# A change to a kernel

A Trainium2 kernel in raw Bass. Each change is traced through the code before it is run; then its result is given, and at the end why.

## The inputs

The reference program's inputs, by name, type and shape:

~~~text
x: float32 [1250, 512]
src: int32 [41250]
dst: int32 [41250]
L0_gnn_W1: float32 [512, 1024]
L0_gnn_att_src1: float32 [8, 128]
L0_gnn_att_dst1: float32 [8, 128]
L0_gnn_b1: float32 [1024]
L0_gnn_W2: float32 [1024, 512]
L0_gnn_att_src2: float32 [8, 64]
L0_gnn_att_dst2: float32 [8, 64]
L0_gnn_b2: float32 [512]
L1_gnn_Wq: float32 [2, 512, 512]
L1_gnn_bq: float32 [2, 512]
L1_gnn_Wk: float32 [2, 512, 512]
L1_gnn_Wv: float32 [2, 512, 512]
L1_gnn_Wo: float32 [2, 512, 512]
L1_gnn_bo: float32 [2, 512]
L1_gnn_W1: float32 [2, 256, 512]
L1_gnn_b1: float32 [2, 256]
L1_gnn_W2: float32 [2, 512, 256]
L1_gnn_b2: float32 [2, 512]
L1_gnn_g1: float32 [2, 512]
L1_gnn_beta1: float32 [2, 512]
L1_gnn_g2: float32 [2, 512]
L1_gnn_beta2: float32 [2, 512]
L1_gnn_ln_g: float32 [512]
L1_gnn_ln_b: float32 [512]
~~~

## The kernel

This version passes the check below. Parts that the changes do not touch are left out, as marked.

~~~python
import itertools
import math
from contextlib import ExitStack, contextmanager
import concourse.bass as bass
from concourse import mybir
ALU = mybir.AluOpType
ACT = mybir.ActivationFunctionType
AX_X = mybir.AxisListType.X
F32 = mybir.dt.float32
F32R = mybir.dt.float32r
F16 = mybir.dt.float16
BF16 = mybir.dt.bfloat16
I32 = mybir.dt.int32
BANK = 512
# ... lines 15 to 21 left out
def pieces(width):
    return [(a, min(BANK, width - a)) for a in range(0, width, BANK)]
# ... lines 24 to 30 left out
        self.item, self.slot, self.turn, self.total = item, slot, turn, total
# ... lines 32 to 50 left out
def wait_item(eng, sem, step, ago=0):
# ... lines 52 to 63 left out
        self.N, self.D = x.shape
        self.P = divisor(self.N)
        self.T = self.N // self.P
        self.H = 8
        self.E = src.shape[0]
        self.chunks = self.E // self.P
        self.ctx = ExitStack()
    def sb(self, name, shape, dt=F32):
        return self.ctx.enter_context(self.nc.sbuf_tensor(name, shape, dt))
    def sem(self, name):
        self.stage_sems.append(self.nc.alloc_semaphore(name))
        return self.stage_sems[-1]
    @contextmanager
    def stage(self, name):
        self.stage_sems = []
# ... lines 79 to 85 left out
    def dram(self, name, shape, dt=F32):
        return self.nc.dram_tensor(name, shape, dt, kind="Internal").ap()
def stage_front(k, ends, x_cols, w, w_turned, atts, x_sb, gat, a_src_rows, log_rows):
    nc, P, T, N, E, H = k.nc, k.P, k.T, k.N, k.E, k.H
    G, R, W, RING, SUMS = k.groups, k.reach, k.span, 40, 3
# ... lines 91 to 96 left out
    CH = M // H
# ... lines 98 to 104 left out
    ROWS = G + 1
# ... lines 106 to 111 left out
        cut = lo + RING - lo % RING
# ... lines 113 to 116 left out
        def sb(what, shape, dt=F32):
# ... lines 118 to 122 left out
        x_high = gat.at("x1_high", [128, 2, K, P], F32R, gat.ROWS + 8 * K * M)
        x_low = gat.at("x1_low", [128, 2, K, P], F32R, gat.ROWS + 8 * K * M + 8 * K * P)
# ... lines 125 to 139 left out
        att = sb("att", [CH, 2, H])
# ... lines 141 to 150 left out
        turned = [k.sem(f"turned{i}_fr") for i in range(2)]
# ... lines 152 to 195 left out
            def turn(g):
                t, at = g // per_tile, g % per_tile
                dsts = P // per_tile
                sp.wait_ge(group_saved, g + 1)
                sp.dma_start(k.log_counts[at * dsts:(at + 1) * dsts, t].rearrange("d (i j) -> d i j", j=W),
                             counts[:, t % 2, at]).then_inc(turned[t % 2], 16)
# ... lines 202 to 312 left out
            def lower_w(c):
                dve.wait_ge(w_high_done, c + 1)
                dve.tensor_tensor(w_low[:, c], w_rows[:, c], w_high[:, c].bitcast(F32), ALU.subtract).then_inc(w_low_done, 1)
# ... lines 316 to 411 left out
            def cut_w(c):
                act.wait_ge(w_loaded[c], 16)
                act.copy(w_high[:, c], w_rows[:, c]).then_inc(w_high_done, 1)
# ... lines 415 to 513 left out
def stage_count_all(k):
    nc, P, T, N = k.nc, k.P, k.T, k.N
    name = "count_all"
    R = divisor(k.chunks, 8)
# ... lines 518 to 597 left out
    nc, P, T, N = k.nc, k.P, k.T, k.N
    with k.stage("stage_logs") as ctx:
        logs = ctx.enter_context(nc.sbuf_tensor("logs", [P, 2, N], F32))
# ... lines 601 to 666 left out
class GatBuffers:
    def __init__(self, k, ctx, hidden):
        nc, P, T, N, D, H = k.nc, k.P, k.T, k.N, k.D, k.H
# ... lines 670 to 673 left out
        self.HALF = T * BANK * 4
        sizes = (2 * self.HALF, 2 * self.HALF, self.padded(16 * N))
        places = [nc.sbuf_base + (-nc.sbuf_base) % 32]
        for size in sizes:
            places.append(places[-1] + size)
        ctx.enter_context(nc.sbuf_tensor("gat_room", [128, sum(sizes) // 4], F32))
        self.HIDDEN, self.ROWS, self.PAIR = places[:3]
# ... lines 681 to 683 left out
        self.rows = self.at("rows1", [P, T, hidden], F32, self.ROWS)
        self.pair = self.at("a_pair", [128, 2, 2, N], F32, self.PAIR)
# ... lines 686 to 690 left out
    def at(self, name, shape, dt, place):
        return self.nc.alloc_sbuf_tensor_at(name, shape, dt, offset=place)
def stage_gat(k, gat, w2, bias1, atts, bias2, x, a_src_rows, log_rows, turned_w, next_w, next_source):
    nc, P, T, N, D, H = k.nc, k.P, k.T, k.N, k.D, k.H
    LAYERS = 2
    PER = H * T
    UNITS = LAYERS * PER
    PROBS, KEPT = 4, 3
    HALF = BANK // 2
    K = w2.shape[0] // 128
    NEXT = D // 128
    FREE_HEADS = 4
    CUT_AT = 56
    A = gat.EARLY
# ... lines 705 to 711 left out
    CH = (gat.hidden // H, w2.shape[1] // H)
    with k.stage("stage_gat") as ctx:
        def sb(what, shape, dt=F32):
            return ctx.enter_context(nc.sbuf_tensor(f"{what}_gat", shape, dt))
        work = nc.sbuf_base + (-nc.sbuf_base) % 32
        room = PROBS * N + KEPT * T * P
        sb("room", [128, room])
        slot = gat.padded(4 * K * P)
        probs = gat.at("probs_gat", [P, PROBS, N], F32, work)
        probs_t = gat.at("probs_t_gat", [P, KEPT, T, P], F32, work + 4 * PROBS * N)
        y_slots = [gat.at(f"y{i}_gat", [128, K, P], F32, work + i * gat.padded(8 * N)) for i in range(2)]
        x_low = [gat.at(f"x_low{i}_gat", [128, K, P], F32R, work + i * gat.padded(8 * N)) for i in range(2)]
        x_high = [gat.at(f"x_high{i}_gat", [128, K, P], F32R, work + i * gat.padded(8 * N) + slot) for i in range(2)]
# ... lines 725 to 737 left out
        neg_max, sums, sums_safe, inverse = (sb(what, [P, COLUMNS]) for what in ("neg_max", "sums", "sums_safe", "inverse"))
# ... lines 739 to 754 left out
        ramp_done, masked, exp_done, sum_safe, inverted, probs_turned, probs_saved, summed, final_done = (
            k.sem(f"{what}_gat") for what in ("ramp_done", "masked", "exp_done", "sum_safe", "inverted", "probs_turned",
                                              "probs_saved", "summed", "final_done"))
        bias_loaded, att_loaded, logs_stored, rows_loaded, a_stored = (
            k.sem(f"{what}_gat") for what in ("bias_loaded", "att_loaded", "logs_stored", "rows_loaded", "a_stored"))
# ... lines 760 to 786 left out
        def turned(u):
            at = (u % 2) * 3 * BANK
            return k.psum[0:P, at:at + T // 2 * HALF].rearrange("p (b c) -> p b c", c=HALF)[:, :, 0:2 * P]
        def out_bank(u):
            at = (6 + u % 2) * BANK
            return k.psum[0:P, at:at + CH[u // PER]]
# ... lines 793 to 852 left out
            def turn(u):
                pe.wait_ge(exp_done, u + 1)
                if u >= 2:
                    pe.wait_ge(probs_saved, u - 1)
                for i in range(T):
                    block_t = pe.transpose(turned(u)[:, i // 2, (i % 2) * P:(i % 2 + 1) * P],
                                           probs[:, u % PROBS, i * P:(i + 1) * P], k.ident[0:P, 0:P])
                block_t.then_inc(probs_turned, 1)
            def weigh(u):
                _, head, _ = place(u)
                pe.wait_ge(probs_saved, u + 1)
                if u >= 2:
                    pe.wait_ge(final_done, u - 1)
                for i in range(T):
                    rows = gat.h1[0:P, head // 4, i, head % 4 * CH[0]:(head % 4 + 1) * CH[0]]
                    total = pe.matmul(out_bank(u), probs_t_slot(u)[:, i], rows, start=i == 0, stop=i == T - 1)
                total.then_inc(summed, 1)
# ... lines 870 to 949 left out
            def exponential(u):
                act.wait_ge(masked, u + 1)
                act.activation(probs[:, u % PROBS], probs[:, u % PROBS], ACT.Exp, scale=-1.0, bias=neg_max[:, column(u)],
                               accum_out=sums[:, column(u)]).then_inc(exp_done, 1)
            def save_turned(u):
                act.wait_ge(probs_turned, u + 1)
                if u == PER:
                    act.wait_ge(a_stored, 32)
                if PER > u >= KEPT:
                    act.wait_ge(summed, u - KEPT + 1)
                if u >= PER + KEPT2:
                    act.wait_ge(summed, PER + pairs_before(u - KEPT2) + 1)
                act.copy(probs_t_slot(u).rearrange("p (b c) n -> p b (c n)", c=2), turned(u)).then_inc(probs_saved, 1)
# ... lines 963 to 982 left out
            def cut_w(c):
                if c % 2 == 0:
                    act.wait_ge(w_loaded[c // 2], 16)
                act.copy(w_high[:, c], w_rows[:, c]).then_inc(w_high_done, 1)
# ... lines 987 to 1082 left out
        def _(dve):
# ... lines 1084 to 1099 left out
            def mask(u):
                t = place(u)[2]
                dve.wait_ge(ramp_done, u + 1)
                dve.tensor_tensor_reduce(probs[:, u % PROBS], probs[:, u % PROBS], k.log_counts[:, t],
                                         -1.0, -FLOOR, ALU.add, ALU.min, neg_max[:, column(u)]).then_inc(masked, 1)
            def safe(u):
                dve.wait_ge(exp_done, u + 1)
                dve.tensor_scalar(sums_safe[:, column(u)], sums[:, column(u)], TINY, None, ALU.add).then_inc(sum_safe, 1)
# ... lines 1108 to 1150 left out
            def lower_w(c):
                dve.wait_ge(w_high_done, c + 1)
                dve.tensor_tensor(w_low[:, c], w_rows[:, c], w_high[:, c].bitcast(F32), ALU.subtract).then_inc(w_low_done, 1)
# ... lines 1154 to 1206 left out
class LayerBuffers:
    def __init__(self, k, ctx, gat, base, hidden):
        nc, P, T, N, D, H = k.nc, k.P, k.T, k.N, k.D, k.H
        C, W, CH = D // 128, 2 * P, D // H
        F = hidden // 128
# ... lines 1212 to 1232 stand in the diff
    def at(self, name, shape, dt, place):
        return self.nc.alloc_sbuf_tensor_at(name, shape, dt, offset=place)
    def halves(self, name, ins, outs, place):
        high = self.at(f"{name}_high", [128, ins, outs], F32R, place)
        low = self.at(f"{name}_low", [128, ins, outs], F32R, place + 4 * ins * outs)
        rows = self.at(f"{name}_rows", [128, ins, outs], F32, place + 4 * ins * outs)
        return rows, high, low
def three_passes(pe, out, x_high, x_low, w_high, w_low, first, last):
# ... lines 1241 to 1247 stand in the diff
    W, CHUNKS = 2 * P, T // 2
    SCALE = float(CH) ** -0.5
    closing = k.layer == 0
    A = gat.EARLY
    LATE = range(A, T)
    def sb(what, shape, dt=F32):
        return ctx.enter_context(nc.sbuf_tensor(f"{what}_qkv{k.layer}", shape, dt))
    def at(what, shape, dt, place):
# ... lines 1256 to 1273 stand in the diff
        e = at("e", [P, 2, D], F32, places.e)
        neg_max, sums, shift, logs_of = (sb(what, [P, T]) for what in ("neg_max", "sums", "shift", "logs_of"))
        stats, moments = sb("stats", [P, T - A, 6]), sb("moments", [P, T - A, 2])
        spread, deviation, inverse = (sb(what, [P, T - A]) for what in ("spread", "deviation", "inverse"))
        max_done, exp_done, logs_done, shift_done, added, stats_done, moments_done, spread_done, deviation_done, \
            inverse_done, normed, turned, cols_saved, rows_stored = (
# ... lines 1280 to 1305 stand in the diff
                sp.dma_start(weights[j][0][:, c], sources[j][c * 128:(c + 1) * 128, :]).then_inc(w_loaded[j][c], 16)
            if j == loaded:
                sp.dma_start(bias[:], bq.rearrange("(c p) -> p c", p=128), allow_slow_non_contiguous=True
                             ).then_inc(bias_loaded, 16)
        if loaded == 3:
            sp.dma_start(bias[:], bq.rearrange("(c p) -> p c", p=128), allow_slow_non_contiguous=True
                         ).then_inc(bias_loaded, 16)
        def store_rows(t):
# ... lines 1314 to 1363 stand in the diff
            if t >= 2:
                pe.wait_ge(cols_saved, t - 1)
            for c in range(C):
                block_t = pe.transpose(turn_bank(t)[:, c * P:(c + 1) * P], gat.y[:, t, c * 128:(c + 1) * 128], k.ident[0:P, 0:P])
            block_t.then_inc(turned, 1)
        def wait_weights(j, s):
            if s == 0 and j >= ready:
                pe.wait_ge(w_low_done, (j - ready + 1) * C)
        def by_columns(i, s):
            _, high, low = weights[i]
# ... lines 1374 to 1378 left out
            for o in range(C):
                for c in range(C):
                    if s == i == o == 0:
                        pe.wait_ge(low_done, c + 1)
                    total = three_passes(pe, product(i, o), x_high[:, s % 2, c], x_low[:, s % 2, c],
                                         high[:, c, o * 128:(o + 1) * 128], low[:, c, o * 128:(o + 1) * 128],
                                         c == 0, c == C - 1)
            total.then_inc((k_summed, q_summed)[i], 1)
        def by_rows(s, tiles):
            _, high, low = weights[2]
            if s >= 1:
                pe.wait_ge(v_saved, s)
            wait_weights(2, s)
            for t in tiles:
# ... lines 1393 to 1399 stand in the diff
            turn(1)
        for s in range(CHUNKS):
            by_columns(0, s)
            if closing and s == 0:
                turn(2)
# ... lines 1405 to 1418 left out
    def project_scalar(act):
        def cut_x(s):
# ... lines 1421 to 1424 left out
            for c in range(C if s == 0 else 0):
                act.copy(x_high[:, 0, c], x[:, c, nodes(0)]).then_inc(high_done, 1)
            if s > 0:
                act.copy(x_high[:, s % 2], x[:, :, nodes(s)]).then_inc(high_done, C)
        def cut_w(j):
            rows, high, _ = weights[j]
            for c in range(C):
                if j >= loaded:
                    act.wait_ge(w_loaded[j][c], 16)
# ... lines 1434 to 1442 stand in the diff
            else:
                act.wait_ge(q_low_done, s)
            act.wait_ge(q_summed, s + 1)
            for o in range(C):
# ... lines 1447 to 1462 stand in the diff
            act.copy(x[:, :, t * P:(t + 1) * P], turn_bank(t).rearrange("p (c n) -> p c n", n=P)).then_inc(cols_saved, 1)
        def exponentials():
            for i, t in enumerate(LATE):
                act.wait_ge(max_done, i + 1)
                if i >= 2:
                    act.wait_ge(exp_done, i - 1)
# ... lines 1469 to 1524 left out
    def project_vector(dve):
# ... lines 1526 to 1534 left out
        def lower_w(j):
            rows, high, low = weights[j]
            for c in range(C):
                dve.wait_ge(w_high_done, (j - ready) * C + c + 1)
                dve.tensor_tensor(low[:, c], rows[:, c], high[:, c].bitcast(F32), ALU.subtract).then_inc(w_low_done, 1)
        def scale_bias():
            dve.wait_ge(bias_loaded, 16)
# ... lines 1542 to 1556 stand in the diff
            dve.scalar_tensor_tensor(gat.y[:, t], gat.g[:, t], shift[:, t:t + 1], gat.y[:, t], ALU.add, ALU.add).then_inc(added, 1)
        def measure(t):
            dve.wait_ge(added, t - A + 1)
            dve.bn_stats(stats[:, t - A], gat.y[:, t]).then_inc(stats_done, 1)
        def measure_late():
            dve.wait_ge(logs_done, 1)
            dve.wait_ge(max_done, len(LATE))
# ... lines 1564 to 1620 left out
                cut_q(s)
                lower_x(s + 2)
        for s in range(CHUNKS - 2, CHUNKS):
# ... lines 1624 to 1685 stand in the diff
                sp.dma_start(logs[a:b, t % KEPT], log_rows[t * P + a:t * P + b, :]).then_inc(logs_loaded[t % KEPT], 16)
        def load_x(i):
            for half in range(2):
                cols = slice(half * D // 2, (half + 1) * D // 2)
                sp.wait_ge(x_stored, 32 * (2 * i + half))
                for a, b in row_parts(P):
                    sp.dma_start(x_tile[a:b], x_rows[i * P + a:i * P + b, cols]).then_inc(x_loaded, 16)
                sp.wait_ge(x_added, 2 * i + half + 1)
# ... lines 1694 to 1709 stand in the diff
                if biased:
                    load_x(t - 2)
        if biased:
            sp.wait_ge(x_stored, 64 * T)
    def attend_gpsimd(pool):
        if biased:
            pool.wait_ge(bias_loaded, 16)
        for i in range(2 * T if biased else 0):
            cols = slice(i % 2 * D // 2, (i % 2 + 1) * D // 2)
# ... lines 1719 to 1743 stand in the diff
            pe.wait_ge(piece_saved, (2 * p + 2) * PIECES)
            if p >= 1:
                pe.wait_ge(att_saved, p)
# ... lines 1747 to 1780 stand in the diff
            act.activation(probs[:, u % SLOTS], probs[:, u % SLOTS], ACT.Exp, scale=-1.0,
                           bias=neg_max[:, column(u)], accum_out=sums[:, column(u)]).then_inc(exp_done, 1)
        def save_turned(u):
            if u >= TURNED:
# ... lines 1785 to 1820 stand in the diff
            if u == 0:
                dve.wait_ge(k.first_logs_loaded, 32 * KEPT)
            if t >= KEPT and u % H == 0:
                dve.wait_ge(logs_loaded[t % KEPT], 32 * (t // KEPT))
# ... lines 1825 to 1831 stand in the diff
            dve.tensor_scalar(sums_safe[:, column(u)], sums[:, column(u)], TINY, None, ALU.add).then_inc(sum_safe, 1)
        def divide(u):
            dve.wait_ge(sum_safe, u + 1)
            dve.reciprocal(inverse[:, column(u)], sums_safe[:, column(u)]).then_inc(inverted, 1)
            dve.wait_ge(inverted, u + 1)
            dve.tensor_scalar(probs[:, u % SLOTS], probs[:, u % SLOTS], inverse[:, column(u)], None, ALU.mult
                              ).then_inc(divided, 1)
        def lower_w(i):
# ... lines 1840 to 1853 stand in the diff
        project_sync, project_tensor, project_scalar, project_vector = project_parts(k, ctx, places, *projected)
        attend_sync, attend_tensor, attend_scalar, attend_vector, attend_gpsimd = attend_parts(k, ctx, places, *attended)
        block = ctx.enter_context(k.nc.Block(f"project_attend{k.layer}"))
# ... lines 1857 to 1873 left out
def stage_tail(k, places, att, x_cols, weights, bo, b1, b2, norms, y, out, next_weights, next_sources, x_biased,
               ln_g):
    nc, P, T, N, D = k.nc, k.P, k.T, k.N, k.D
    C, F = D // 128, b1.shape[0] // 128
    W, CHUNKS = 2 * P, T // 2
    with k.stage("stage_tail") as ctx:
        def sb(what, shape, dt=F32):
            return ctx.enter_context(nc.sbuf_tensor(f"{what}_tl{k.layer}", shape, dt))
        def at(what, shape, dt, place):
            return places.at(f"{what}_tl{k.layer}", shape, dt, place)
        wo, w1, w2 = ((high, low) for _, high, low in weights)
# ... lines 1885 to 1896 left out
        closing = not next_weights
# ... lines 1898 to 1912 left out
        def nodes(s):
            return slice(s % CHUNKS * W, (s % CHUNKS + 1) * W)
# ... lines 1915 to 1921 left out
        def half(h):
# ... lines 1923 to 1945 left out
        def _(pe):
            def project(s):
                if s > 0:
                    pe.wait_ge(low_done, (s + 1) * C)
                for o in range(C):
                    if s >= 1:
                        pe.wait_ge(added, (s - 1) * C + o + 1)
                    for c in range(C):
                        if s == 0 and o == 0:
                            pe.wait_ge(low_done, c + 1)
                        total = three_passes(pe, result(o), in_high[:, s % 2, c], in_low[:, s % 2, c],
# ... lines 1957 to 1959 left out
            def widen(s):
# ... lines 1961 to 1963 left out
                for o in range(F):
                    for c in range(C):
                        total = three_passes(pe, hidden(s, o), in_high[:, s % 2, c], in_low[:, s % 2, c],
# ... lines 1967 to 2193 left out
def stage_final(k, cols, y, out):
    nc, P, T, N, D = k.nc, k.P, k.T, k.N, k.D
    C = D // 128
    W = 2 * P
    GROUPS = T // 2
    RING = 8
    with k.stage("stage_final") as ctx:
        def sb(what, shape, dt=F32):
            return ctx.enter_context(nc.sbuf_tensor(f"{what}_fin", shape, dt))
# ... lines 2203 to 2205 left out
        scaled, scaled_first, turned, gained, added, stats_done, moments_done, out_stored = (
            k.sem(f"{what}_fin") for what in ("scaled", "scaled_first", "turned", "gained", "added", "stats_done", "moments_done",
                                              "out_stored"))
# ... lines 2209 to 2221 left out
        def nodes(i):
            return slice(i * W, (i + 1) * W)
# ... lines 2224 to 2232 left out
            def turn(t):
                pe.wait_ge(scaled, t // 2 * C + C // 2)
                if t == 0:
                    pe.wait_ge(scaled_first, C // 2)
                if t >= RING:
                    pe.wait_ge(gained, t - RING + 1)
                for c in range(C):
                    block_t = pe.transpose(z_bank(t)[:, c * 128:(c + 1) * 128], cols[:, c, t * P:(t + 1) * P], k.ident[:])
                block_t.then_inc(turned, 1)
# ... lines 2242 to 2323 left out
def build(nc, **a):
    src, dst, x = a["src"], a["dst"], a["x"]
    k = Kernel(nc, x, src)
    P, T, N, D, H = k.P, k.T, k.N, k.D, k.H
    with k.ctx:
        k.psum = k.ctx.enter_context(nc.psum_tensor("banks", [128, 8 * BANK], F32))
# ... lines 2330 to 2337 left out
        feature_cols = k.sb("feature_cols", [128, D // 128, N])
# ... lines 2339 to 2342 left out
        log_rows = k.dram("log_rows", [N, N])
        x_rows = k.dram("x_rows", [N, D])
        x_cols = k.dram("x_cols", [D, N])
        x_biased = k.dram("x_biased", [N, D])
        with ExitStack() as gat_ctx:
            gat = GatBuffers(k, gat_ctx, hidden)
            with ExitStack() as edge_ctx:
# ... lines 2350 to 2365 left out
                found = nc.values_load(k.edges_found[0:1, 0:1], min_val=0, max_val=k.E)
# ... lines 2367 to 2372 left out
            w = {name: a[f"L1_gnn_{name}"] for name in ("Wq", "Wk", "Wv", "Wo", "W1", "W2", "bq", "bo", "b1", "b2",
                                                        "g1", "beta1", "g2", "beta2")}
            next_w = (gat.at("wk0_rows", [128, D // 128, D], F32, gat.HIDDEN + 4 * D * D // 128),
                      gat.at("wk0_high", [128, D // 128, D], F32R, gat.HIDDEN),
                      gat.at("wk0_low", [128, D // 128, D], F32R, gat.HIDDEN + 4 * D * D // 128))
# ... lines 2378 to 2387 stand in the diff
            inputs = [[next_w if (layer, name) == (0, "wk") else places.halves(f"{name}{layer}", C, D, place)
                       for name, place in (("wk", places.wk), ("wq", places.wq), ("wv", places.wv))] for layer in range(layers)]
# ... lines 2390 to 2407 stand in the diff
                           ((w["g1"][layer], w["beta1"][layer]), (w["g2"][layer], w["beta2"][layer])), y, feature_cols,
                           inputs[layer + 1] if layer + 1 < layers else (), sources[-1], x_biased, a["L1_gnn_ln_g"])
        stage_final(k, feature_cols, y, a["out"])
# ... lines 2411 to 2413 left out
TURNED = tuple(f"L1_gnn_{name}" for name in ("Wq", "Wk", "Wv", "Wo", "W1", "W2"))
def kernel(**inputs):
# ... lines 2416 to 2421 left out
        array = np.asarray(inputs[name])
        if name in TURNED:
            array = array.transpose(0, 2, 1)
        array = np.ascontiguousarray(array)
        arrays[f"in_{name}_dram"] = array
        args[name] = nc.dram_tensor(f"in_{name}_dram", array.shape, mybir.dt.from_np(array.dtype), kind="ExternalInput").ap()
    places = divisor(inputs["x"].shape[0])
    for name, array in (("ends_by_place", np.stack([np.asarray(inputs[v]).reshape(-1, places).T for v in ("src", "dst")], 1)),
                        ("x_by_feature", np.asarray(inputs["x"]).T),
                        ("L0_gnn_W1_by_output", np.asarray(inputs["L0_gnn_W1"]).T),
                        ("L0_gnn_att_src1_by_channel", np.asarray(inputs["L0_gnn_att_src1"]).T),
                        ("L0_gnn_att_dst1_by_channel", np.asarray(inputs["L0_gnn_att_dst1"]).T)):
        array = np.ascontiguousarray(array)
# ... lines 2435 to 2440 left out
~~~

## The check

Each version is built for the chip and then run in the instruction-level simulator with its race detector on. The run must end, and the outputs must be finite and agree with the reference within bounds. A version can fail by a data race, a semaphore race, a deadlock, NaN or inf, wrong values, a read of memory that it has not written, or a refusal by the build. The simulator fills memory that was never written with NaN and refuses most reads of bytes that still belong to an earlier tile.

## Change 1, to the kernel above

~~~diff
--- before.py
+++ after.py
@@ -1212,21 +1212,21 @@
         self.nc = nc
         weight = 4 * C * D
         q_size, x_size = 4 * C * W, 8 * C * W
-        self.k_halves = base
-        self.q_out = base + 4 * H * N
+        self.k_high, self.k_low = base, base + 4 * C * N
+        self.w1 = base + 8 * C * N
         self.wk = gat.HIDDEN
         self.x_high = self.wk + 2 * weight
-        self.x_low, self.k_low = self.x_high + x_size, self.x_high + 2 * x_size
+        self.x_low = self.x_high + x_size
+        self.wo = self.x_high
+        self.w2 = self.wo + 2 * weight
         self.y, self.v_rows = gat.ROWS, gat.ROWS + gat.HALF
-        self.q_first = gat.ROWS + 2 * gat.HALF
-        self.wq = self.q_first + 8 * H * W
+        room = gat.ROWS + 2 * gat.HALF
+        self.q_chunks = (self.w1, room, room + 8 * C * W, self.w2, self.wk)
+        self.wq = room + 16 * C * W
         self.wv = self.wq + 2 * weight
         self.q = self.wv + 2 * weight
         self.e = self.q + q_size
-        self.w1, self.wo = self.q_out, self.x_high
-        self.w2 = self.wo + 2 * weight
         self.bias_rows = self.w1 + 8 * C * F * 128
-        self.q_second = self.wk
         self.probs = self.wq
         self.in_high = base
         ctx.enter_context(nc.sbuf_tensor("layer_room", [128, (self.e + 8 * D - base) // 4], F32))
@@ -1241,7 +1241,7 @@
     pe.matmul(out, w_high, x_high, start=first, stop=False)
     pe.matmul(out, w_high, x_low, start=False, stop=False)
     return pe.matmul(out, w_low, x_high, start=False, stop=last)
-def project_parts(k, ctx, places, x, x_cols, sources, weights, ready, loaded, bq, q_rows, q_first, k_halves, v_rows, logs, log_rows,
+def project_parts(k, ctx, places, x, x_cols, sources, weights, ready, loaded, bq, q_chunks, k_high, k_low, v_rows, logs, log_rows,
               gat, x_rows):
     nc, P, T, N, D, H = k.nc, k.P, k.T, k.N, k.D, k.H
     C, CH = D // 128, D // H
@@ -1256,18 +1256,13 @@
         return places.at(f"{what}_qkv{k.layer}", shape, dt, place)
     x_high, x_low = (at(what, [128, 2, C, W], F32R, place) for what, place in (("x_high", places.x_high), ("x_low", places.x_low)))
     q = at("q", [128, C, W], F32, places.q)
-    q_out = at("q_out", [128, 2, C, W], F32R, places.q_out)
-    k_low = at("k_low", [128, 2, C, W], F32R, places.k_low)
     bias, scaled_bias = sb("bias", [128, C]), sb("scaled_bias", [128, C])
     bias_loaded, bias_scaled, high_done, low_done, q_summed, k_summed, v_summed, q_saved, q_high_done, \
         q_low_done, k_high_done, k_low_done, v_saved = (
             k.sem(f"{what}_qkv{k.layer}") for what in ("bias_loaded", "bias_scaled", "high_done", "low_done", "q_summed",
                                               "k_summed", "v_summed", "q_saved", "q_high_done", "q_low_done",
                                               "k_high_done", "k_low_done", "v_saved"))
-    k.q_stored = nc.alloc_semaphore(f"q_stored{k.layer}")
-    k_stored = [k.sem(f"k_stored{slot}_qkv{k.layer}") for slot in range(2)]
     x_stored, prefetched = k.sem(f"x_stored_qkv{k.layer}"), k.sem(f"prefetched_qkv{k.layer}")
-    q_first_loaded = k.sem(f"q_first_loaded_qkv{k.layer}")
     w_loaded = [[k.sem(f"w_loaded{j}_{c}_qkv{k.layer}") for c in range(C)] for j in range(3)]
     w_high_done, w_low_done = k.sem(f"w_high_done_qkv{k.layer}"), k.sem(f"w_low_done_qkv{k.layer}")
     if closing:
@@ -1280,26 +1275,23 @@
                 k.sem(f"{what}_qkv{k.layer}") for what in (
                     "max_done", "exp_done", "logs_done", "shift_done", "added", "stats_done", "moments_done", "spread_done",
                     "deviation_done", "inverse_done", "normed", "turned", "cols_saved", "rows_stored"))
-    k.q_saved, k.k_summed, k.k_low_done, k.v_summed, k.v_saved, k.k_stored = q_saved, k_summed, k_low_done, v_summed, v_saved, k_stored
-    k.q_first_loaded, k.first_logs_loaded, k.cols_stored = q_first_loaded, prefetched, x_stored
+    k.q_saved, k.q_low_done, k.k_low_done, k.v_summed, k.v_saved = q_saved, q_low_done, k_low_done, v_summed, v_saved
+    k.first_logs_loaded, k.cols_stored = prefetched, x_stored
     def by_feature(i):
         return k.psum[:, i * 2 * BANK:(i + 1) * 2 * BANK].rearrange("p (b c) -> p b c", b=C // 2)[:, :, 0:2 * W].rearrange(
             "p b (c n) -> p b c n", c=2)
     def product(i, o):
         at = (i * 2 + o // 2) * BANK + o % 2 * W
         return k.psum[:, at:at + W]
-    def v_bank(t):
-        return k.psum[0:P, (4 + t) * BANK:(5 + t) * BANK]
+    def v_bank(s, t):
+        at = (4 + t if s < CHUNKS - 1 else 6 + t) * BANK
+        return k.psum[0:P, at:at + BANK]
     def turn_bank(t):
         return k.psum[:, (6 + t % 2) * BANK:(6 + t % 2) * BANK + C * P]
     def like_banks(v):
         return v.rearrange("p (b c) n -> p b c n", c=2)
-    def own(odd):
-        return slice(odd * CH, (odd + 1) * CH)
     def nodes(s):
         return slice(s * W, (s + 1) * W)
-    def k_at(rows, odd, s):
-        return k_halves[own(rows)].rearrange("p (c odd) n -> p odd c n", odd=2)[:, odd][:, :, nodes(s)]
     def project_sync(sp):
         for j in range(loaded, 3):
             for c in range(C):
@@ -1314,50 +1306,17 @@
             sp.wait_ge(normed, t + 1)
             for a, b in row_parts(P):
                 sp.dma_start(x_rows[t * P + a:t * P + b, :], gat.y[a:b, t, :]).then_inc(rows_stored, 16)
-        def store_k(r):
-            sp.wait_ge(k_low_done, r + 1)
-            for odd in range(2):
-                sp.dma_start(k_at(1 - odd, odd, r).bitcast(F32), k_low[own(odd), r % 2].bitcast(F32)
-                             ).then_inc(k_stored[r % 2], 16)
-        def store_q(r):
-            sp.wait_ge(q_low_done, r + 1)
-            for odd in range(2):
-                for half in range(2):
-                    sp.dma_start(q_rows.rearrange("r c (pair odd) half n -> r odd half c pair n", odd=2)[r, odd, half],
-                                 q_out[own(odd), half].bitcast(F32)).then_inc(k.q_stored, 16)
         def load_logs(t):
             for a, b in row_parts(P):
                 sp.dma_start(logs[a:b, t], log_rows[t * P + a:t * P + b, :]).then_inc(prefetched, 16)
         if closing:
-            for t in range(A):
+            for t in range(T):
                 store_rows(t)
-        store_k(0)
-        store_q(0)
-        if closing:
-            for t in LATE:
-                store_rows(t)
-        else:
-            load_logs(0)
-            load_logs(1)
-        store_k(1)
-        store_q(1)
-        sp.wait_ge(k.q_stored, 64)
-        for copy in range(2):
-            sp.dma_start(q_first[own(copy)].bitcast(F32), q_rows[0]).then_inc(q_first_loaded, 16)
-        store_k(2)
-        store_q(2)
-        if closing:
             sp.wait_ge(cols_saved, T)
             sp.wait_ge(rows_stored, 32 * T)
-            load_logs(0)
-            load_logs(1)
+        for t in range(4):
+            load_logs(t)
         sp.dma_start(x_cols.rearrange("(c p) n -> p c n", p=128), x[:]).then_inc(x_stored, 16)
-        store_k(3)
-        store_q(3)
-        load_logs(2)
-        load_logs(3)
-        store_k(4)
-        store_q(4)
     def project_tensor(pe):
         def turn(t):
             pe.wait_ge(normed, t + 1)
@@ -1393,7 +1352,7 @@
                 for c in range(C):
                     xh, xl = (v[:, s % 2, c, t * P:(t + 1) * P] for v in (x_high, x_low))
                     for i, (v, w) in enumerate(((xh, high), (xh, low), (xl, high))):
-                        total = pe.matmul(v_bank(t), v, w[:, c, :], start=c == 0 and i == 0, stop=c == C - 1 and i == 2)
+                        total = pe.matmul(v_bank(s, t), v, w[:, c, :], start=c == 0 and i == 0, stop=c == C - 1 and i == 2)
             total.then_inc(v_summed, 1)
         if closing:
             turn(0)
@@ -1434,9 +1393,7 @@
                 act.copy(high[:, c], rows[:, c]).then_inc(w_high_done, 1)
         def save_k(s):
             act.wait_ge(k_summed, s + 1)
-            for odd in range(2):
-                saved = act.copy(like_banks(k_at(odd, odd, s)), by_feature(0)[own(odd)])
-            saved.then_inc(k_high_done, 1)
+            act.copy(like_banks(k_high[:, :, nodes(s)]), by_feature(0)).then_inc(k_high_done, 1)
         def save_q(s):
             if s == 0:
                 act.wait_ge(bias_scaled, 1)
@@ -1447,16 +1404,14 @@
                 saved = act.activation(q[:, o], product(1, o), ACT.Identity, bias=scaled_bias[:, o:o + 1], scale=SCALE)
             saved.then_inc(q_saved, 1)
             act.wait_ge(q_saved, s + 1)
-            if s >= 1:
-                act.wait_ge(k.q_stored, s * 64)
-            act.copy(q_out[:, 0], q[:]).then_inc(q_high_done, 1)
+            act.copy(q_chunks[s][:, 0], q[:]).then_inc(q_high_done, 1)
         def save_last_v(t):
             act.wait_ge(v_summed, CHUNKS + t)
-            act.copy(v_rows[:, T - 2 + t, :], v_bank(t)).then_inc(v_saved, 1)
+            act.copy(v_rows[:, T - 2 + t, :], v_bank(CHUNKS - 1, t)).then_inc(v_saved, 1)
         def save_v(s):
             act.wait_ge(v_summed, s + 1)
             for t in range(2):
-                saved = act.copy(v_rows[:, s * 2 + t, :], v_bank(t))
+                saved = act.copy(v_rows[:, s * 2 + t, :], v_bank(s, t))
             saved.then_inc(v_saved, 1)
         def save_cols(t):
             act.wait_ge(turned, t + 1)
@@ -1542,15 +1497,11 @@
             dve.tensor_scalar(scaled_bias[:], bias[:], SCALE, None, ALU.mult).then_inc(bias_scaled, 1)
         def cut_k(s):
             dve.wait_ge(k_high_done, s + 1)
-            if s >= 2:
-                dve.wait_ge(k_stored[s % 2], 32 * (s // 2))
-            for odd in range(2):
-                cut = dve.tensor_tensor(like_banks(k_low[own(odd), s % 2]), by_feature(0)[own(odd)],
-                                        like_banks(k_at(odd, odd, s).bitcast(F32)), ALU.subtract)
-            cut.then_inc(k_low_done, 1)
+            dve.tensor_tensor(like_banks(k_low[:, :, nodes(s)]), by_feature(0), like_banks(k_high[:, :, nodes(s)].bitcast(F32)),
+                              ALU.subtract).then_inc(k_low_done, 1)
         def cut_q(s):
             dve.wait_ge(q_high_done, s + 1)
-            dve.tensor_tensor(q_out[:, 1], q[:], q_out[:, 0].bitcast(F32), ALU.subtract).then_inc(q_low_done, 1)
+            dve.tensor_tensor(q_chunks[s][:, 1], q[:], q_chunks[s][:, 0].bitcast(F32), ALU.subtract).then_inc(q_low_done, 1)
         def top(t):
             dve.tensor_reduce(neg_max[:, t:t + 1], gat.g[:, t], AX_X, ALU.max, negate=True).then_inc(max_done, 1)
         def add(t):
@@ -1624,62 +1575,62 @@
             cut_k(s)
             cut_q(s)
     return project_sync, project_tensor, project_scalar, project_vector
-def attend_parts(k, ctx, places, q_rows, q_first, k_halves, v_rows, logs, log_rows, weights, sources, att, x_rows, ln_b, x_biased):
+def attend_parts(k, ctx, places, q_chunks, k_high, k_low, v_rows, logs, log_rows, weights, sources, att, x_rows, ln_b, x_biased):
     nc, P, T, N, D, H = k.nc, k.P, k.T, k.N, k.D, k.H
     CH = D // H
     W = 2 * P
     UNITS, CHUNKS = T * H, T // 2
     PAIRS = UNITS // 2
+    PER_TILE, PER_CHUNK = H // 2, H
     KEPT = 4
     SLOTS = 4
     TURNED = 4
-    CUT_AT = 32
     COLUMNS = 16
     CUTS = ((0, 4), (4, 7), (7, 10))
     PIECES = len(CUTS)
-    RING = 4
     biased = k.layer == 0
     def sb(what, shape, dt=F32):
         return ctx.enter_context(nc.sbuf_tensor(f"{what}_att{k.layer}", shape, dt))
     def at(what, shape, dt, place):
         return places.at(f"{what}_att{k.layer}", shape, dt, place)
-    q = (q_first, at("q", [128, H, 2, W], F32R, places.q_second))
     probs = at("probs", [P, SLOTS, N], F32, places.probs)
     probs_t = at("probs_t", [P, TURNED, T, P], F32, places.probs + 4 * SLOTS * N)
     neg_max, sums, sums_safe, inverse = (sb(what, [P, COLUMNS]) for what in ("neg_max", "sums", "sums_safe", "inverse"))
     x_tile, bias_rows = sb("x_tile", [P, D // 2]), at("bias_rows", [P, D], F32, places.bias_rows)
     x_loaded, x_added, x_stored = (k.sem(f"{what}_att{k.layer}") for what in ("x_loaded", "x_added", "x_stored"))
     bias_loaded = k.sem(f"bias_loaded_att{k.layer}")
-    k.stage_sems.append(k.q_stored)
-    q_loaded = [k.sem(f"q_loaded{i}_att{k.layer}") for i in range(2)]
     logs_loaded = [k.sem(f"logs_loaded{i}_att{k.layer}") for i in range(KEPT)]
-    rows_loaded, w_high_done, w_low_done = (k.sem(f"{what}_att{k.layer}") for what in ("rows_loaded", "w_high_done", "w_low_done"))
+    rows_loaded, last_rows_loaded, w_high_done, w_low_done = (
+        k.sem(f"{what}_att{k.layer}") for what in ("rows_loaded", "last_rows_loaded", "w_high_done", "w_low_done"))
     cuts = []
     for rows, high, low in weights:
         step = BANK // rows.shape[2]
         cuts += [(rows, high, low, a, a + step) for a in range(0, rows.shape[1], step)]
+    late = weights[-1][0].shape[1] * weights[-1][0].shape[2] // BANK
+    cut_at = {2 * PER_CHUNK + 2 * i: i for i in range(len(cuts) - late)}
+    cut_at.update({(CHUNKS - 1) * PER_CHUNK + 3 + i: len(cuts) - late + i for i in range(late)})
     scored, masked, exp_done, sum_safe, inverted, divided, piece_turned, piece_saved, summed, att_saved = (
         k.sem(f"{what}_att{k.layer}") for what in ("scored", "masked", "exp_done", "sum_safe", "inverted", "divided",
                                           "piece_turned", "piece_saved", "summed", "att_saved"))
-    scores = k.psum[0:P, 0:N]
-    def turned(u, j):
+    def scores(odd):
+        return k.psum[0:P, odd * N:(odd + 1) * N]
+    def columns(odd):
+        lo, hi = odd * N, (odd + 1) * N
+        edges = [lo] + [b for b in range(0, 8 * BANK, BANK) if lo < b < hi] + [hi]
+        found = list(zip(edges, edges[1:]))
+        return found[-1:] + found[:-1] if odd == 0 else found[1:] + found[:1]
+    def turned(j):
         lo, hi = CUTS[j]
-        at = (3 + (u * PIECES + j) % RING) * BANK
+        at = (5 + j) * BANK + (P if j == PIECES - 1 else 0)
         return k.psum[0:P, at:at + (hi - lo) * P]
     out_bank = k.psum[:, 7 * BANK:7 * BANK + P]
     def tile_of(u):
         return u // H
+    def own(odd):
+        return slice(odd * CH, (odd + 1) * CH)
     def column(u):
         return slice(u % COLUMNS, u % COLUMNS + 1)
     def attend_sync(sp):
-        def load_q(r):
-            if r == 1:
-                sp.wait_ge(k.q_stored, 64 * (T // 2))
-                sp.wait_ge(k.k_summed, CHUNKS)
-            if r >= 2:
-                sp.wait_ge(scored, (r - 1) * 2 * H)
-            for copy in range(2):
-                sp.dma_start(q[r % 2][copy * CH:(copy + 1) * CH].bitcast(F32), q_rows[r]).then_inc(q_loaded[r % 2], 16)
         def load_logs(t):
             sp.wait_ge(masked, (t - KEPT + 1) * H)
             for a, b in row_parts(P):
@@ -1694,16 +1645,16 @@
                 for a, b in row_parts(P):
                     sp.dma_start(x_biased[i * P + a:i * P + b, cols], x_tile[a:b]).then_inc(x_stored, 16)
         for r in range(T // 2):
-            if r > 0:
-                load_q(r)
             if biased and r == 0:
                 sp.dma_start(bias_rows[:], ln_b.rearrange("(o d) -> o d", o=1).to_broadcast([P, D])).then_inc(bias_loaded, 16)
             if r == 1:
                 sp.wait_ge(k.v_summed, CHUNKS + 1)
-                for i in range(2):
-                    sp.wait_ge(k.k_stored[i], 32 * ((CHUNKS + 1 - i) // 2))
-                for (rows, _, _), source in zip(weights, sources):
+                sp.wait_ge(scored, 2 * H)
+                for (rows, _, _), source in zip(weights[:-1], sources[:-1]):
                     sp.dma_start(rows[:], source).then_inc(rows_loaded, 16)
+            if r == CHUNKS - 1:
+                sp.wait_ge(scored, r * 2 * H)
+                sp.dma_start(weights[-1][0][:], sources[-1]).then_inc(last_rows_loaded, 16)
             for t in (2 * r + 2, 2 * r + 3):
                 if KEPT <= t < T:
                     load_logs(t)
@@ -1719,25 +1670,32 @@
             pool.wait_ge(x_loaded, 32 * (i + 1))
             pool.tensor_tensor(x_tile[:], x_tile[:], bias_rows[:, cols], ALU.add).then_inc(x_added, 1)
     def attend_tensor(pe, by_rows):
-        def score(u):
-            t, h = tile_of(u), u % H
-            r = t // 2
-            if u % (2 * H) == 0 and r > 0:
-                pe.wait_ge(q_loaded[r % 2], 32 * ((r + 1) // 2))
-            if u >= 1:
-                pe.wait_ge(masked, u)
-            for half in range(2):
-                for a, width in pieces(N):
-                    total = pe.matmul(scores[:, a:a + width], q[r % 2][:, h, half, t % 2 * P:(t % 2 + 1) * P],
-                                      k_halves[:, h, a:a + width], start=half == 0, stop=half == 1)
-            total.then_inc(scored, 1)
+        def score(p):
+            t, c = p // PER_TILE, p % PER_TILE
+            halves = q_chunks[t // 2][:, :, c, t % 2 * P:(t % 2 + 1) * P]
+            if p >= 1:
+                pe.wait_ge(masked, 2 * p)
+            even, odd = columns(0), columns(1)
+            streams = []
+            for o, found in ((0, even), (1, odd)):
+                begin = 0
+                for a, b in found:
+                    for i in range(3):
+                        streams.append((begin, o, a, b, i))
+                        begin += b - a
+            for _, o, a, b, i in sorted(streams):
+                half, keys = ((0, k_high), (0, k_low), (1, k_high))[i]
+                total = pe.matmul(k.psum[0:P, a:b], halves[own(o), half], keys[own(o), c, a - o * N:b - o * N],
+                                  start=i == 0, stop=i == 2)
+                if i == 2 and (a, b) == (even, odd)[o][-1]:
+                    total.then_inc(scored, 1)
         def turn(u):
             pe.wait_ge(divided, u + 1)
             for j, (lo, hi) in enumerate(CUTS):
-                if u * PIECES + j >= RING:
-                    pe.wait_ge(piece_saved, u * PIECES + j - RING + 1)
+                if u >= 1:
+                    pe.wait_ge(piece_saved, (u - 1) * PIECES + j + 1)
                 for i in range(lo, hi):
-                    block_t = pe.transpose(turned(u, j)[:, (i - lo) * P:(i - lo + 1) * P],
+                    block_t = pe.transpose(turned(j)[:, (i - lo) * P:(i - lo + 1) * P],
                                            probs[:, u % SLOTS, i * P:(i + 1) * P], k.ident[0:P, 0:P])
                 block_t.then_inc(piece_turned, 1)
         def weigh(p):
@@ -1747,34 +1705,25 @@
             for i in range(T):
                 for u in (2 * p, 2 * p + 1):
                     odd, h = u % 2, u % H
-                    total = pe.matmul(out_bank[odd * CH:(odd + 1) * CH], v_rows[:, i, h * CH:(h + 1) * CH],
+                    total = pe.matmul(out_bank[own(odd)], v_rows[:, i, h * CH:(h + 1) * CH],
                                       probs_t[:, u % TURNED, i], start=i == 0, stop=i == T - 1)
             total.then_inc(summed, 1)
         by_rows(CHUNKS - 1, (0,))
-        pe.wait_ge(k.q_first_loaded, 32)
-        for i in range(2):
-            pe.wait_ge(k.k_stored[i], 32 * ((CHUNKS + 1 - i) // 2))
         pe.wait_ge(k.k_low_done, CHUNKS)
         pe.wait_ge(k.q_saved, CHUNKS)
-        score(0)
-        by_rows(CHUNKS - 1, (1,))
-        score(1)
-        score(2)
-        pe.wait_ge(k.v_saved, CHUNKS + 1)
-        turn(0)
-        score(3)
-        turn(1)
-        score(4)
-        score(5)
-        for p in range(1, PAIRS):
-            turn(2 * p)
-            turn(2 * p + 1)
-            if 2 * p + 4 < UNITS:
-                score(2 * p + 4)
-            weigh(p - 1)
-            if 2 * p + 5 < UNITS:
-                score(2 * p + 5)
-        weigh(PAIRS - 1)
+        pe.wait_ge(k.q_low_done, CHUNKS)
+        for p in range(PAIRS + 2):
+            if p < PAIRS:
+                score(p)
+            if p == 0:
+                by_rows(CHUNKS - 1, (1,))
+            if p == 1:
+                pe.wait_ge(k.v_saved, CHUNKS + 1)
+            if 1 <= p <= PAIRS:
+                turn(2 * p - 2)
+                turn(2 * p - 1)
+            if p >= 2:
+                weigh(p - 2)
     def attend_scalar(act, save_last_v):
         def exponential(u):
             act.wait_ge(masked, u + 1)
@@ -1785,36 +1734,33 @@
                 act.wait_ge(summed, (u - TURNED) // 2 + 1)
             for j, (lo, hi) in enumerate(CUTS):
                 act.wait_ge(piece_turned, u * PIECES + j + 1)
-                act.copy(probs_t[:, u % TURNED, lo:hi].rearrange("p c n -> p (c n)"), turned(u, j)).then_inc(piece_saved, 1)
+                act.copy(probs_t[:, u % TURNED, lo:hi].rearrange("p c n -> p (c n)"), turned(j)).then_inc(piece_saved, 1)
         def save_att(p):
             t = tile_of(2 * p)
             if p == 0:
                 act.wait_ge(k.cols_stored, 16)
             act.wait_ge(summed, p + 1)
-            act.copy(att[:, p % (H // 2), t * P:(t + 1) * P], out_bank).then_inc(att_saved, 1)
+            act.copy(att[:, p % PER_TILE, t * P:(t + 1) * P], out_bank).then_inc(att_saved, 1)
         def cut_w(i):
             rows, high, _, a, b = cuts[i]
             if i == 0:
-                act.wait_ge(rows_loaded, 16 * len(weights))
+                act.wait_ge(rows_loaded, 16 * (len(weights) - 1))
+            if i == len(cuts) - late:
+                act.wait_ge(last_rows_loaded, 16)
             act.copy(high[:, a:b], rows[:, a:b]).then_inc(w_high_done, 1)
-        for u in range(2):
-            save_last_v(u)
-            exponential(u)
-        save_turned(0)
-        exponential(2)
-        save_turned(1)
-        exponential(3)
-        exponential(4)
-        for p in range(1, PAIRS):
-            for u in (2 * p, 2 * p + 1):
-                save_turned(u)
-            for u in (2 * p + 3, 2 * p + 4):
-                if u < UNITS:
-                    exponential(u)
-            save_att(p - 1)
-            if 2 * p in range(CUT_AT, CUT_AT + 4 * len(cuts), 4):
-                cut_w((2 * p - CUT_AT) // 4)
-        save_att(PAIRS - 1)
+        for p in range(PAIRS + 2):
+            if 1 <= p <= PAIRS:
+                save_turned(2 * p - 2)
+            for u in (2 * p, 2 * p + 1) if p < PAIRS else ():
+                if p == 0:
+                    save_last_v(u)
+                exponential(u)
+            if 1 <= p <= PAIRS:
+                save_turned(2 * p - 1)
+            if p >= 2:
+                save_att(p - 2)
+            if p in cut_at:
+                cut_w(cut_at[p])
     def attend_vector(dve):
         def mask(u):
             t = tile_of(u)
@@ -1825,7 +1771,7 @@
             dve.wait_ge(scored, u + 1)
             if u >= SLOTS:
                 dve.wait_ge(piece_turned, (u - SLOTS + 1) * PIECES)
-            dve.tensor_tensor_reduce(probs[:, u % SLOTS], scores, logs[:, t % KEPT],
+            dve.tensor_tensor_reduce(probs[:, u % SLOTS], scores(u % 2), logs[:, t % KEPT],
                                      -1.0, -FLOOR, ALU.add, ALU.min, neg_max[:, column(u)]).then_inc(masked, 1)
         def safe(u):
             dve.wait_ge(exp_done, u + 1)
@@ -1840,14 +1786,14 @@
             rows, high, low, a, b = cuts[i]
             dve.wait_ge(w_high_done, i + 1)
             dve.tensor_tensor(low[:, a:b], rows[:, a:b], high[:, a:b].bitcast(F32), ALU.subtract).then_inc(w_low_done, 1)
-        mask(0)
-        for u in range(UNITS):
-            if u + 1 < UNITS:
-                mask(u + 1)
-            safe(u)
-            divide(u)
-            if u - 8 in range(CUT_AT, CUT_AT + 4 * len(cuts), 4):
-                lower_w((u - 8 - CUT_AT) // 4)
+        for p in range(PAIRS):
+            mask(2 * p)
+            mask(2 * p + 1)
+            if p - 1 in cut_at:
+                lower_w(cut_at[p - 1])
+            for u in (2 * p, 2 * p + 1):
+                safe(u)
+                divide(u)
     return attend_sync, attend_tensor, attend_scalar, attend_vector, attend_gpsimd
 def stage_project_attend(k, places, projected, attended):
     with k.stage(f"stage_project_attend{k.layer}") as ctx:
@@ -2378,10 +2324,9 @@
             stage_gat(k, gat, a["L0_gnn_W2"], a["L0_gnn_b1"], (a["L0_gnn_att_src2"], a["L0_gnn_att_dst2"]), a["L0_gnn_b2"],
                       a["x"], a_src_rows, log_rows, feature_place, next_w, w["Wk"][0].rearrange("(c p) o -> p c o", p=128))
         logs_ctx.close()
-        C, CH = D // 128, D // H
+        C = D // 128
         F = w["b1"].shape[1] // 128
         layers = w["Wq"].shape[0]
-        q_rows = k.dram("q_rows", [T // 2, CH, H, 2, 2 * P])
         k.norm_scale, k.norm_shift = k.sb("norm_scale", [128, 2, D // 128]), k.sb("norm_shift", [128, 2, D // 128])
         with ExitStack() as ctx:
             places = LayerBuffers(k, ctx, gat, nc.sbuf_base + (-nc.sbuf_base) % 32, F * 128)
@@ -2390,18 +2335,19 @@
             for layer in range(layers):
                 k.layer = layer
                 sources = [[w[name][i] for name in ("Wk", "Wq", "Wv")] for i in range(layer, min(layer + 2, layers))]
-                k_halves = places.at(f"k_halves{layer}", [2 * CH, H, N], F32R, places.k_halves)
+                k_high, k_low = (places.at(f"k_{half}{layer}", [128, C, N], F32R, place)
+                                 for half, place in (("high", places.k_high), ("low", places.k_low)))
                 v_rows = places.at(f"v_rows{layer}", [P, T, D], F32, places.v_rows)
                 y = places.at(f"logs_or_y{layer}", [128, C, N], F32, places.y)
                 logs = y[0:P]
-                q_first = places.at(f"q_first{layer}", [2 * CH, H, 2, 2 * P], F32R, places.q_first)
+                q_chunks = [places.at(f"q_chunk{i}_{layer}", [128, 2, C, 2 * P], F32R, place) for i, place in enumerate(places.q_chunks)]
                 weights = [places.halves(f"{name}{layer}", ins, outs, place) for name, ins, outs, place in (
                     ("wo", C, D, places.wo), ("w1", C, F * 128, places.w1), ("w2", F, D, places.w2))]
                 stage_project_attend(
                     k, places,
-                    (feature_cols, x_cols, sources[0], inputs[layer], 1, 3 if layer else 1, w["bq"][layer], q_rows, q_first,
-                     k_halves, v_rows, logs, log_rows, gat, x_rows),
-                    (q_rows, q_first, k_halves, v_rows, logs, log_rows, weights,
+                    (feature_cols, x_cols, sources[0], inputs[layer], 1, 3 if layer else 1, w["bq"][layer], q_chunks,
+                     k_high, k_low, v_rows, logs, log_rows, gat, x_rows),
+                    (q_chunks, k_high, k_low, v_rows, logs, log_rows, weights,
                      [w[name][layer].rearrange("(c p) o -> p c o", p=128) for name in ("Wo", "W1", "W2")],
                      feature_cols, x_rows, a["L1_gnn_ln_b"], x_biased))
                 stage_tail(k, places, feature_cols, x_cols, weights, w["bo"][layer], w["b1"][layer], w["b2"][layer],
~~~

### Trace

1. The diff in order.
- `LayerBuffers`: `k_high` at base, `k_low` at base+4CN, `w1` at base+8CN; five `q_chunks` places; the `q_out`, `q_first`, `q_second` and old `k_low` places go.
- `project_parts`: K and Q stay in SBUF; the `k_stored`, `q_stored`, `q_first_loaded` semaphores and their DMAs go; `v_bank(s, t)` uses banks 6 and 7 for the last chunk; all four `load_logs` run early.
- `attend_parts`: `scores(odd)` spans columns 0 to 2N; `turned(j)` sits in banks 5, 6, 7 (the last at offset P); `out_bank` stays in bank 7; new `columns`, `cut_at`, `late`, `last_rows_loaded`; the loops run over pairs.
- `build`: drops `q_rows`, makes `k_high`, `k_low`, `q_chunks`.

2. Sizes. `CUTS` ends at 10, so T=10, CHUNKS=5, UNITS=80, PAIRS=40. `out_bank[own(odd)]` fills 128 rows, so CH=64, D=512, C=4. Scores of 2N must end before bank 5, so N is at most 1280. The following uses N=1250, P=125, W=250; P=128 changes no conclusion.

3. SBUF places. `w1` is base+8CN = base+40000, equal to the old base+4HN, so chunk 0 (8CW = 8000 bytes) takes the old `q_out` bytes. Chunks 1 and 2 fill the 16000 bytes of old `q_first`, and `wq` follows at room+16000 as before. Chunk 3 at `w2` = wk+32768 follows `x_low`, which ends at wk+32384, and ends at wk+40768, below ROWS at HIDDEN+40960. `layer_room` does not grow. These places are disjoint.

4. Does chunk 4 overwrite a live `wk`? `save_q(4)` waits `q_summed` 5. The printed loop issues `by_columns(0, s)` at the head of each trip; the call for Q is left out. With Q after K in the trip, the last reads of `wk` precede that value, since matmuls complete in order. Nothing printed contradicts it.

5. Weight loads over Q. At r=1 the sync queue waits `v_summed` 6 and `scored` 2H=16, so tiles 0 and 1, all of chunk 0, have been scored before `w1` rows land. `w2` waits `scored` 64 at r=4, and chunk 3 serves p=24 to 31, that is u up to 63. The `wo` bytes lie over `x_high` and `x_low`, last read by the final V product, which `v_summed` 6 covers.

6. Cuts. The room between `w2` and ROWS is 8192 bytes, so F=2: `wo` gives 4 cuts, `w1` 2, `w2` 2, and `late`=2. `cut_at` is 16, 18, ..., 26 for 0 to 5, then 35 and 36. `lower_w` runs one pair later. `rows_loaded` counts 32 for two DMAs, and the third has its own semaphore. Consistent.

7. Probs over weights. `probs` slot 3 covers wq+15000 to wq+20000 and reaches `wv` at wq+16384. `mask(3)` needs `score(1)`, issued after `by_rows(CHUNKS - 1, (1,))`. `probs_t` begins at wq+20000 and is written after `turn(0)`, behind `v_saved` 6. The read of `q` by `cut_q(4)` is covered by `pe.wait_ge(k.q_low_done, CHUNKS)`.

8. Score arithmetic. Head 2c+odd lies in partitions `own(odd)` of chunk c, in K and Q alike, so `halves[own(o), half]` and `keys[own(o), c, ...]` match. Three products leave out only low by low. Operands start at partitions 0 and 64, legal row positions.

9. Accumulation in bank 2. Even columns are (1024,1250), (0,512), (512,1024); odd are (1536,2048), (2048,2500), (1250,1536). Even finishes its bank 2 group at begins 0, 226, 452; odd opens its own at 2892. The clearing of written bits by the later `start` therefore meets a finished group, and the two row tiles are far apart in that bank.

10. Does the DVE read bank 2 while PE writes it? The sorted tail is 2726 even, 2892 odd, 3178 odd, 3238 even (increments `scored`), 3464 odd. After 3238, `scored` is 2p+1 and `mask(2p)` may begin on `scores(0)`, columns 0 to 1250, with 1024 to 1250 in bank 2. The matmul at 3464 still writes 1250 to 1536, also bank 2, the same partitions. Bytes differ, but no wait orders that matmul with this mask. The Trainium skill's PSUM page says a TensorE write and a VectorE read in one bank and quadrant collide whatever the columns.

11. Bank 7. `turned(2)` takes columns P to 4P, `out_bank` 0 to P. In trip p PE issues `turn(2p-1)`, then `weigh(p-2)`, whose wait is `piece_saved` (2(p-2)+2)·3 = 6(p-1), covering pieces only through u=2p-3. For p=2, `weigh(0)` waits 6 while ACT still has `save_turned(3)` piece 2 to copy from bank 7. The earlier turn(3) waits reach only u=2. So twenty matmuls may write bank 7 while ACT reads it. `att_saved` does not help, as the latest copy it is waited for, `save_att(p-3)`, precedes `save_turned(2p-1)` on ACT. The previous layout gave `out_bank` a bank of its own and each ring piece another.

12. The reverse pair: `save_att(p-2)` follows `save_turned(2p-1)` on ACT, and `turn(2p)` piece 2 needs only `piece_saved` 6p. PE may transpose into bank 7 during that copy. This is unordered too.

13. Deadlock. ACT trip 1: `save_turned(0)`, exp 2, exp 3, `save_turned(1)`; PE trip 1: `score(1)`, `turn(0)`, `turn(1)`. `score(2)` waits `masked` 4, which needs only `scored` 4 plus DVE's earlier divides. `weigh(0)` waits `piece_saved` 6, all before ACT's trip 2. `save_turned(4)` needs `summed` 1, issued in PE trip 2. At the end, trips 40 and 41 drain. No cycle.

14. First PE uses. `score(0)` writes banks 0 to 4. Banks 0 and 1 are released by `k_low_done` 5, banks 2 and 3 by `q_saved` 5, bank 4 by `v_saved` 4 inside `by_rows`. The last V tiles in 6 and 7 are released by `v_saved` 6 before `turn(0)`.

15. Logs. In layer 0 `load_logs` follows `cols_saved` T and `rows_stored` 32T; `first_logs_loaded` reaches 128 = 32·KEPT. Some of the other tenants of those bytes are in lines left out.

16. Weighing. Addresses, counts, arithmetic and progress close. What stays open is PSUM bank sharing between engines: bank 2 in every pair (step 10) and bank 7 from p=2 (steps 11, 12). Bytes never overlap, so a byte-only detector would let it by; the bank rule makes it a conflict. The forecast is a PSUM bank conflict, first at `mask(0)` against the last odd matmul of `score(0)`.

Verdict before the run: it fails with a data race (chance of passing: 40 in 100).

### Result

The version failed with a data race.

~~~text
PsumBankConflict: PSUM bank conflict (core 0): PE WRITE(banks) and the earlier PE WRITE(banks) both use PSUM bank 2, partitions 0-31, and nothing orders them: the earlier instruction is PE instruction #5130 and engine PE is only synchronized with PE instructions through #5114. PSUM collision: two Tensor Engine matmuls from different row tiles (stationary operands at SBUF partitions 0 and 64, tiling mode 64x128) write the same PSUM bank quadrant (partitions 0-124 and 0-124) without ordering. The PE array runs different row tiles of one tiling mode concurrently; on trn2 this is NRT error 1004 (PSUM_COLLISION) at 4 or more fp32 columns per matmul and silently wrong sums at 1-2 columns.
Prior Instruction I-11352 :  PE Matmult out=[dt.float32@banks_set+1024:[[4096, 125], [1, 226]]] in=[dt.float32r@k_high0_10449_set+1024:[[5000, 64], [1, 226]], dt.float32r@q_chunk0_0_10453_set+1000:[[2000, 64], [1, 125]]] start_tensor_calc=False stop_tensor_calc=True tile_size=(64, 128) tile_position=(0, 0) 
Current Instruction I-11363 :  PE Matmult out=[dt.float32@banks_set+1250:[[4096, 125], [1, 286]]] in=[dt.float32r@k_high0_10449_set+320000:[[5000, 64], [1, 286]], dt.float32r@q_chunk0_0_10453_set+128000:[[2000, 64], [1, 125]]] start_tensor_calc=True stop_tensor_calc=False tile_size=(64, 128) tile_position=(64, 0) 
~~~

## Trying a fix

The earlier write, PE instruction #5130, is I-11352: row tile 0 closes the even group at columns 1024 to 1250. I-11363, row tile 64, opens the odd group at 1250 in the same bank 2. `score` puts no wait between them; PE is synchronized only through #5114. Step 9 took distance for order. The change's packed `scores(odd)`, beginning at `odd * N`, set it off. A completion count must precede the odd bank 2 group; separate three-bank halves would leave too little room for turning. The same sharing also needs mending elsewhere: `mask(2p)` reads bank 2 before the odd group ends, and `turned(2)` shares bank 7 with `out_bank`. So masks must wait for the pair, and turning must stay in banks 5 and 6.

~~~diff
--- before.py
+++ after.py
@@ -1589,4 +1589,5 @@
     CUTS = ((0, 4), (4, 7), (7, 10))
     PIECES = len(CUTS)
+    RING = 2
     biased = k.layer == 0
     def sb(what, shape, dt=F32):
@@ -1600,4 +1601,5 @@
     x_loaded, x_added, x_stored = (k.sem(f"{what}_att{k.layer}") for what in ("x_loaded", "x_added", "x_stored"))
     bias_loaded = k.sem(f"bias_loaded_att{k.layer}")
+    bank_closed = k.sem(f"bank_closed_att{k.layer}")
     logs_loaded = [k.sem(f"logs_loaded{i}_att{k.layer}") for i in range(KEPT)]
     rows_loaded, last_rows_loaded, w_high_done, w_low_done = (
@@ -1620,7 +1622,7 @@
         found = list(zip(edges, edges[1:]))
         return found[-1:] + found[:-1] if odd == 0 else found[1:] + found[:1]
-    def turned(j):
+    def turned(u, j):
         lo, hi = CUTS[j]
-        at = (5 + j) * BANK + (P if j == PIECES - 1 else 0)
+        at = (5 + (u * PIECES + j) % RING) * BANK
         return k.psum[0:P, at:at + (hi - lo) * P]
     out_bank = k.psum[:, 7 * BANK:7 * BANK + P]
@@ -1686,6 +1688,10 @@
             for _, o, a, b, i in sorted(streams):
                 half, keys = ((0, k_high), (0, k_low), (1, k_high))[i]
+                if o == 1 and i == 0 and (a, b) == odd[-1]:
+                    pe.wait_ge(bank_closed, p + 1)
                 total = pe.matmul(k.psum[0:P, a:b], halves[own(o), half], keys[own(o), c, a - o * N:b - o * N],
                                   start=i == 0, stop=i == 2)
+                if o == 0 and i == 2 and (a, b) == even[0]:
+                    total.then_inc(bank_closed, 1)
                 if i == 2 and (a, b) == (even, odd)[o][-1]:
                     total.then_inc(scored, 1)
@@ -1693,8 +1699,8 @@
             pe.wait_ge(divided, u + 1)
             for j, (lo, hi) in enumerate(CUTS):
-                if u >= 1:
-                    pe.wait_ge(piece_saved, (u - 1) * PIECES + j + 1)
+                if u * PIECES + j >= RING:
+                    pe.wait_ge(piece_saved, u * PIECES + j - RING + 1)
                 for i in range(lo, hi):
-                    block_t = pe.transpose(turned(j)[:, (i - lo) * P:(i - lo + 1) * P],
+                    block_t = pe.transpose(turned(u, j)[:, (i - lo) * P:(i - lo + 1) * P],
                                            probs[:, u % SLOTS, i * P:(i + 1) * P], k.ident[0:P, 0:P])
                 block_t.then_inc(piece_turned, 1)
@@ -1735,5 +1741,5 @@
             for j, (lo, hi) in enumerate(CUTS):
                 act.wait_ge(piece_turned, u * PIECES + j + 1)
-                act.copy(probs_t[:, u % TURNED, lo:hi].rearrange("p c n -> p (c n)"), turned(j)).then_inc(piece_saved, 1)
+                act.copy(probs_t[:, u % TURNED, lo:hi].rearrange("p c n -> p (c n)"), turned(u, j)).then_inc(piece_saved, 1)
         def save_att(p):
             t = tile_of(2 * p)
@@ -1769,5 +1775,5 @@
             if t >= KEPT and u % H == 0:
                 dve.wait_ge(logs_loaded[t % KEPT], 32 * (t // KEPT))
-            dve.wait_ge(scored, u + 1)
+            dve.wait_ge(scored, u // 2 * 2 + 2)
             if u >= SLOTS:
                 dve.wait_ge(piece_turned, (u - SLOTS + 1) * PIECES)
~~~

`bank_closed` rises once per pair, before its wait in PE order. `mask(2p)` now follows both halves, and `masked` guards the next pair's bank 2. Two ring banks hold at most 500 columns per piece, leaving bank 7 to `out_bank`. Turning in trip p needs saves that require `summed` p-2, from trip p-1, and that stand on ACT behind the exponentials of pair p, which `score(p)` scores before the turning, so no cycle appears. Left-out code or a hidden SBUF fault remains the main risk; the outlook is favourable. Chance of passing: 80 in 100.

The patched version passed the check.

The run confirms that the completion wait, the pair-wide mask wait and the moved turning slots pass together; no hunk was tested alone, and nothing was run on a chip. The patch cures the fault. It gives up the even mask's overlap with the odd group and the third turning slot. Two claims go too far. "too little room for turning": one bank would still hold any piece. "must stay in banks 5 and 6": waits could guard bank 7.

## Why change 1 failed

The Trainium skill's PSUM page decides the case: different row tiles may not access one bank at the same time, and software must synchronise them. The earlier kernel scored with 128-row operands (`k_halves`, `q_first`), which form a single row tile.

Harm on a chip from this pair is unclear: ten other matmuls, five on each row tile, separate the two, and the TensorE page has matmuls finishing in program order.

The trace in hindsight. The trace reached the outcome by a wrong cause: step 16 forecasts the DVE read of step 10 and leaves open only bank sharing between engines, but the message names two PE writes. Step 9 held the true pair and closed it falsely: "the two row tiles are far apart in that bank". The 2214 stream columns from 678 to 2892 are issue order with no wait.

The message shows neither step 10 nor steps 11 and 12, but by the printed waits all three are unordered. The patched version removes them: `mask` waits for both halves of the pair, and `turned` leaves bank 7 to `out_bank`.

Step 4 rested on left-out calls, and F=2 in step 6 was inferred.

To carry over. When a change splits matmuls over row tiles, such as stationary operands at partitions 0 and 64, list the PSUM banks each row tile writes, and require an order by a semaphore wait, direct or through another engine's waits, or by an explicit drain, wherever two row tiles of one tiling mode share a bank and quadrant, even with disjoint columns and distant issue slots.
